# Residual gated recurrent network over 512 steps, batch 8, 512 units

A Trainium2 kernel in Tile, and a series of changes to it. Each change is traced through the code, then its result is given.

The kernel runs 512 recurrent steps; the 512 units lie as four chunks of 128 partitions, and the state sits in slot 2 of the eight rotating `hTs` tiles, eight batch rows per step. In each step TensorE adds the products of the state with `wa` and `wd` onto input terms and biases already in the PSUM banks `A`, `D` and `H` (in step 0 `xps[0]` stands in for `A`), VectorE transposes 32-by-32 blocks out of them, and ScalarE applies sigmoid and tanh. Short VectorE scans over tiles of two or three slots then combine the gates: `memory` forms the tanh argument and `update` the new state, each per half `hf` and chunk `q`. GpSimd adds `x` into `ot` for the store, while the input products of later chunks, in a Strassen-like scheme, are dealt out over the steps. The code runs under `tc.manual_schedule()`; tracked tile accesses and a few manual dependencies order the engines, and `act` drops the write-after-write edge to the last write under the same key.

## The reference

~~~python
import numpy as np
import jax
import jax.numpy as jnp
def _softmax(x, axis=-1):
    return jax.nn.softmax(x, axis=axis)
def _gelu(x):
    return jax.nn.gelu(x, approximate=True)
def _silu(x):
    return jax.nn.silu(x)
def _sigmoid(x):
    return jax.nn.sigmoid(x)
def _layernorm(x, axis=-1, eps=1e-05):
    m = jnp.mean(x, axis=axis, keepdims=True)
    v = jnp.var(x, axis=axis, keepdims=True)
    return (x - m) / jnp.sqrt(v + eps)
def _scatter_add(tgt, idx, src, axis=0):
    return tgt.at[idx].add(src)
def _segment_sum(src, seg, n):
    return jax.ops.segment_sum(src, seg, n)
kernel_name = 'mk_cond_resid_d1_seqx_r2_0a40cd'
def setup_inputs(seed: int=0):
    np.random.seed(seed)
    _w = jnp.asarray
    def _rec_inputs():
        import jax
        import jax.numpy as jnp
        _rk = jax.random.key(seed)
        x = -0.000125 + 0.9999 * jax.random.normal(jax.random.fold_in(_rk, 1), (8, 512, 512), jnp.float32)
        _lenS = 512 - jax.random.randint(jax.random.fold_in(_rk, 7), (8,), 0, max(1, 512 // 4) + 1, jnp.int32)
        _lenS2 = 512 - jax.random.randint(jax.random.fold_in(_rk, 8), (8,), 0, max(1, 512 // 4) + 1, jnp.int32)
        cond_1024 = -0.00493535 + 1.00056 * jax.random.normal(jax.random.fold_in(_rk, 11), (8, 512), jnp.float32)
        return (x, cond_1024)
    x, cond_1024 = _rec_inputs()
    def _L0_cond_setup():
        import jax, jax.numpy as jnp
        import numpy as np
        INPUT_DIM = 512
        LATENT_DIM = 512
        key = jax.random.key(seed)
        ks = jax.random.split(key, 8)
        B, T = (64, 256)
        concat_dim = INPUT_DIM + LATENT_DIM
        s = lambda fan_in: 1.0 / np.sqrt(fan_in)
        return {'x': jax.random.normal(ks[0], (B, T, INPUT_DIM), dtype=jnp.float32), 'h0': jax.random.normal(ks[1], (B, LATENT_DIM), dtype=jnp.float32), 'w_W': jax.random.uniform(ks[2], (concat_dim, 2 * LATENT_DIM), jnp.float32, -s(concat_dim), s(concat_dim)), 'w_b': jax.random.uniform(ks[3], (2 * LATENT_DIM,), jnp.float32, -s(concat_dim), s(concat_dim)), 'wx_W': jax.random.uniform(ks[4], (INPUT_DIM, LATENT_DIM), jnp.float32, -s(INPUT_DIM), s(INPUT_DIM)), 'wx_b': jax.random.uniform(ks[5], (LATENT_DIM,), jnp.float32, -s(INPUT_DIM), s(INPUT_DIM)), 'wh_W': jax.random.uniform(ks[6], (LATENT_DIM, LATENT_DIM), jnp.float32, -s(LATENT_DIM), s(LATENT_DIM)), 'wh_b': jax.random.uniform(ks[7], (LATENT_DIM,), jnp.float32, -s(LATENT_DIM), s(LATENT_DIM))}
    _L0_cond_all = _L0_cond_setup()
    _L0_cond_in = {k: v for k, v in _L0_cond_all.items() if k in ('w_W', 'w_b', 'wx_W', 'wx_b', 'wh_W', 'wh_b')}
    del _L0_cond_all
    return {'x': x, 'cond_1024': cond_1024, 'L0_cond_w_W': _L0_cond_in['w_W'], 'L0_cond_w_b': _L0_cond_in['w_b'], 'L0_cond_wx_W': _L0_cond_in['wx_W'], 'L0_cond_wx_b': _L0_cond_in['wx_b'], 'L0_cond_wh_W': _L0_cond_in['wh_W'], 'L0_cond_wh_b': _L0_cond_in['wh_b']}
def reference(x, cond_1024, L0_cond_w_W, L0_cond_w_b, L0_cond_wx_W, L0_cond_wx_b, L0_cond_wh_W, L0_cond_wh_b):
    import jax
    import jax.numpy as jnp
    def _L0_cond_ref(x, h0, w_W, w_b, wx_W, wx_b, wh_W, wh_b):
        import jax, jax.numpy as jnp
        import numpy as np
        INPUT_DIM = 512
        LATENT_DIM = 512
        xT = jnp.swapaxes(x, 0, 1)
        def step(h, x_t):
            fused = jax.nn.sigmoid(jnp.concatenate([x_t, h], axis=-1) @ w_W + w_b)
            hidden_state, output_state = jnp.split(fused, 2, axis=-1)
            memory_state = x_t @ wx_W + wx_b + hidden_state * (h @ wh_W + wh_b)
            h_new = output_state * h + (1.0 - output_state) * jnp.tanh(memory_state)
            return (h_new, h_new)
        _, hs = jax.lax.scan(step, h0, xT)
        return jnp.swapaxes(hs, 0, 1)
    x = x + _L0_cond_ref(x, cond_1024, L0_cond_w_W, L0_cond_w_b, L0_cond_wx_W, L0_cond_wx_b, L0_cond_wh_W, L0_cond_wh_b)
    return x
_drawn_inputs = setup_inputs
def setup_inputs(seed=0):
    import zlib
    import numpy as np
    out = dict(_drawn_inputs(seed))
    spreads = {}
    factors = {'L0_cond_w_b': 25.789, 'L0_cond_wx_b': 2.765, 'L0_cond_wh_b': 5.617}
    for name, (base, spread) in spreads.items():
        noise = np.random.default_rng([zlib.crc32(name.encode()), seed]).standard_normal(out[name].shape)
        drawn = base * np.exp(spread * noise) if base else spread * noise
        out[name] = jnp.asarray(drawn.astype(out[name].dtype))
    for name, factor in factors.items():
        out[name] = (out[name] * factor).astype(out[name].dtype)
    return out
~~~

## The kernel

This version passes the check below.

~~~python
from contextlib import ExitStack
import concourse.bass as bass
import concourse.tile as tile
from concourse import mybir
from concourse._compat import with_exitstack
F32 = mybir.dt.float32
BF16 = mybir.dt.bfloat16
AF = mybir.ActivationFunctionType
ALU = mybir.AluOpType
PSUM = bass.MemoryType.PSUM
P = 128
NQ = 4
GS = 4
B = 8
HU = 64
DVE_FILL = 23
IDLE = 5
LAST = 4
SYNC = mybir.DependencyInfo(mybir.DependencyClass.Sync, mybir.DependencyReason.DATA)
ORDER = "A0 A1 A2 A3 D0 D1 D2 D3 H2 H3"
FIRST = "A0 A1 x A2 x x A3 H0 H1 H2 H3 x D0 D1 D2 D3"
BANKS = {"A": 256, "D": 128, "H": 64}
HALF = 192
BL = 96
STAGES = (2, 5, 3, 1, 6, 7, 4)
FRESH = (2, 5, 1)
ORDERS = ("ABCD", "ABDC", "ABCD", "ABCD", "ABDC", "ABCD", "CDAB")
PASS = {
    "A": (0, ((1, 0, 0), (2, 0, 0)), HALF),
    "B": (0, ((5, HALF, 0), (4, HALF, 0)), HALF),
    "C": (1, ((6, 0, 0), (7, BL, 0)), HALF),
    "D": (1, ((3, HALF, 0), (3, 0, BL)), BL),
}
WIDE = (384, 288)
FCOL = (0, 384, 768, 960, 576, 1152, 192)
PIECE = (((0, 384), (384, 672)), ((960, 1344), (672, 960)))
LEAD = 17
AHEAD = (
    (((), ""), ((0,), "AD"), ((1, 2, 3), "H")),
    (((0,), "A"), ((1,), "D"), ((2, 3), "H")),
    (((0,), "A"), ((1, 2, 3), "D"), ((), "H")),
    (((0,), "A"), ((1, 2), "D"), ((3,), "H")),
)
PLAIN = (5, 6, 7, 8, 9, 14)
DONE = (5, 9, 14)
COLS = slice(64, 448)
SC = slice(128, 512)
XP = {"A": slice(0, 256), "X": slice(256, 384), "D": slice(384, 512), "H": slice(512, 576)}
@with_exitstack
def tile_cond_rnn_residual(
    ctx: ExitStack,
    tc: tile.TileContext,
    x: bass.AP,
    xh: bass.AP,
    wx_d: bass.AP,
    wa_d: bass.AP,
    wd_d: bass.AP,
    wd3_d: bass.AP,
    out: bass.AP,
    TC: int,
):
    nc = tc.nc
    NCH = x.shape[0]
    T = NCH * TC
    NG = T // GS
    const = ctx.enter_context(tc.tile_pool(name="const", bufs=1))
    xin_p = ctx.enter_context(tc.tile_pool(name="xin", bufs=4))
    out_p = ctx.enter_context(tc.tile_pool(name="outp", bufs=3))
    work = ctx.enter_context(tc.tile_pool(name="work", bufs=4))
    psum = ctx.enter_context(tc.tile_pool(name="psum", bufs=1, space=PSUM))
    xins = {}
    NX = NQ * TC * B // 2
    head = const.tile([P, 512 + NX + NQ * B], F32, name="head")
    nc.sync.dma_start(out=head, in_=xh)
    bias = head[:, :512]
    hin = head[:, 512 + NX :].rearrange("p (k b) -> p k b", k=NQ)
    def load_x(c, half=slice(0, 2), ks=slice(0, NQ)):
        if c < NCH:
            if c not in xins:
                xins[c] = xin_p.tile([P, 2, NQ, TC * B // 2], F32, tag="xin", name=f"xin_{c}")
            nc.sync.dma_start(
                out=xins[c][:, half, ks],
                in_=x[c].rearrange("p (e k n) -> p e k n", e=2, k=NQ)[:, half, ks],
            )
    def x_of(c, k, t, n):
        e, t = divmod(t, TC // 2)
        if c == 0 and e == 0:
            first = head[:, 512 : 512 + NX].rearrange("p (k n) -> p k n", k=NQ)
            return first[:, k, t * B : (t + n) * B]
        return xins[c][:, e, k, t * B : (t + n) * B]
    wx = const.tile([P, NQ, NQ, 384], F32, name="wx")
    for k in range(NQ):
        nc.sync.dma_start(out=wx[:, k], in_=wx_d[k])
        if k == 0:
            load_x(0, 1)
    wa = const.tile([P, NQ, NQ, 256], F32, name="wa")
    for k in range(NQ):
        nc.sync.dma_start(out=wa[:, k], in_=wa_d[k])
        if k == 0:
            load_x(1, slice(0, 1))
    wd = const.tile([P, NQ, NQ, 128], F32, name="wd")
    nc.sync.dma_start(out=wd[:, :3], in_=wd_d)
    nc.sync.dma_start(out=wd[:, 3], in_=wd3_d)
    load_x(1, slice(1, 2))
    def pair(n, name, rows, slots):
        return const.tile([P, 2, rows, slots], F32, name=name).rearrange("p c n s -> p n c s")
    NH = 2 * GS
    hTs = [const.tile([P, 2, 2, 32, 3], F32, name=f"hT{i}") for i in range(NH)]
    hT = [[t_[:, hf].rearrange("p c n s -> p n c s") for t_ in hTs] for hf in range(2)]
    md0 = [[pair(n, f"md0{n}{i}", 32, m) for i in range(2)] for n, m in (("A", 2), ("B", 3))]
    md1 = [[pair(n, f"md1{n}{i}", 32, m) for i in range(2)] for n, m in (("A", 2), ("B", 3))]
    hd0 = [[pair(n, f"hd0{n}{i}", m, 3) for i in range(2)] for n, m in (("A", B), ("B", 32))]
    zeros = const.tile([P, 512], F32, name="zeros")
    nc.vector.memset(zeros, 0.0)
    none = const.tile([P, 128], BF16, name="none")
    nc.vector.memset(none, 0.0)
    nc.scalar.activation(const.tile([P, 1], F32, name="table"), zeros[:, :1], AF.Sigmoid)
    for n, t_ in enumerate(hd0[0] + hd0[1] + md0[0] + md0[1] + hT[0] + hT[1] + md1[1]):
        (nc.vector if n < DVE_FILL else nc.gpsimd).memset(t_, 0.0)
    for t_ in md0[1]:
        nc.gpsimd.memset(t_[:, :, :, 1], 1.0)
    for t_ in hd0[0] + hd0[1]:
        nc.gpsimd.memset(t_[:, :, :, 1], -1.0)
    idle = const.tile([P, IDLE], F32, name="idle")
    tw = const.tile([P, 4, 2, NQ, HALF], F32, name="tw")
    ti = const.tile([P, 7, 4, 2, HALF], F32, name="ti")
    so = [const.tile([P, 4, 2, 2, 32], F32, name=f"so{q}") for q in range(2)]
    si = [const.tile([P, 7, 4, 32], F32, name=f"si{q}") for q in range(2)]
    off = [const.tile([P, 7 * BL], F32, name=f"off{b}") for b in range(2)]
    ee = [const.tile([P, 7 * BL], F32, name=f"ee{n}") for n in range(3)]
    ff = [const.tile([P, 7 * HALF], F32, name=f"ff{n}") for n in range(2)]
    tt = const.tile([P, 7 * BL], F32, name="tt")
    xs = [const.tile([P, 576], F32, name=f"xs{n}") for n in range(4)]
    def state(hf, i, slot=2):
        s = i % GS
        return hT[hf][i % NH][:, B * s : B * s + B, :, slot]
    ctx.enter_context(tc.manual_schedule())
    whole = [{n: psum.tile([P, 512], F32, name=f"{n}{q}") for n in BANKS} for q in range(2)]
    banks = [{n: whole[q][n][:, :w] for n, w in BANKS.items()} for q in range(2)]
    xps = [psum.tile([P, 512], F32, name=f"xp{q}") for q in range(2)]
    def mm(out_, lhsT, rhs, start=False):
        nc.tensor.matmul(
            out_, lhsT, rhs, start=start, stop=False, skip_group_check=True
        )
    for t_ in xps + [whole[1]["H"], whole[1]["A"]] + list(banks[0].values()):
        mm(t_, none, none[:, :1].broadcast_to([P, t_.shape[1]]), start=True)
    for n in range(2):
        mm(whole[1]["D"], zeros[:, :128], zeros, start=n == 0)
    def bank_of(g):
        return {2: whole[1]["H"], 3: whole[1]["A"], 4: whole[1]["D"]}.get(g, xps[g % 2])
    def x_pass(g, k, at=slice(0, 384)):
        c, t0 = divmod(g * GS, TC)
        for j in range(NQ):
            mm(
                bank_of(g)[32 * j : 32 * j + 32, COLS][:, at],
                x_of(c, k, t0, GS),
                wx[:, k, j, at],
            )
    def weight_sum(n, k=slice(0, 2), j=slice(0, NQ)):
        a, b = [
            (wx_of(0, 1), wx_of(0, 0)),
            (wx_of(1, 1), tw[:, 0]),
            (wx_of(1, 1), wx_of(0, 1)),
            (wx_of(1, 0), tw[:, 1]),
        ][n]
        at = (slice(0, P), k, j)
        nc.vector.tensor_tensor(tw[:, n][at], a[at], b[at], ALU.subtract)
    def wx_of(kh, nh):
        return wx[:, 2 * kh : 2 * kh + 2, :, HALF * nh : HALF * nh + HALF]
    for t_ in off:
        nc.gpsimd.memset(t_, 0.0)
    for t_ in xs:
        nc.gpsimd.memset(t_[:, :64], 0.0)
    for t_ in xs[1:] + xs[:1]:
        nc.gpsimd.tensor_copy(t_[:, 64:128], bias[:, :64])
        nc.gpsimd.tensor_copy(t_[:, 512:], bias[:, 448:])
    c0 = COLS.start
    for b in range(2):
        rows = slice(64 * b, 64 * b + 64)
        nc.gpsimd.tensor_copy(off[b][:64, :HALF], bias[rows, c0 : c0 + HALF])
        nc.gpsimd.tensor_tensor(
            off[b][:64, HALF : 2 * HALF],
            bias[rows, c0 + HALF : c0 + 2 * HALF],
            bias[rows, c0 : c0 + HALF],
            ALU.subtract,
        )
    for hf in range(2):
        for slot in (0, 2):
            nc.vector.tensor_copy(
                state(hf, 0, slot), hin[:, 2 * hf : 2 * hf + 2].rearrange("p c b -> p b c")
            )
    written = {}
    def act(key, out_, in_, func, **kw):
        inst = nc.scalar.activation(out_, in_, func, **kw).ins
        if key in written:
            tc.declare_no_dep(inst, written[key], reason="ordered through VectorE")
        written[key] = inst
        return inst
    def seed(g):
        at = COLS if g else slice(0, 512)
        nc.scalar.copy(bank_of(g)[:, at], bias[:, at])
    def passes(*todo):
        for v in todo:
            x_pass(*v)
            yield
    def keep(g):
        nc.scalar.copy(xs[g % GS][:, SC], bank_of(g)[:, COLS])
    def source(g, c0, c1):
        return xs[g % GS][:, c0:c1] if g else xps[0][:, c0 - 64 : c1 - 64]
    def spread(g, names):
        for n in names:
            skip = 64 if n == "A" and not g else 0
            nc.scalar.copy(banks[g % 2][n][:, skip:], source(g, XP[n].start + skip, XP[n].stop))
    def turn_x(g, e):
        c0 = XP["X"].start + 32 * e
        nc.vector.transpose(md1[e // 2][g % 2][:, :, e % 2, 1 + e // 2], source(g, c0, c0 + 32))
    def block(at, k, b, j=slice(0, 2)):
        j = slice(2 * b + j.start, 2 * b + j.stop)
        if at < 2:
            return wx[:, 2 * at + k, j, :HALF]
        if at == 2:
            return wx[:, 2 + k, j, HALF:]
        return tw[:, at - 3, k, j]
    def inner_weight(n, p, j=slice(0, 2)):
        a, b = [
            (block(p, 0, 1, j), block(p, 0, 0, j)),
            (block(p, 1, 1, j), ti[:, p, 0, j]),
            (block(p, 1, 1, j), block(p, 0, 1, j)),
            (block(p, 1, 0, j), ti[:, p, 1, j]),
        ][n]
        nc.vector.tensor_tensor(ti[:, p, n, j], a, b, ALU.subtract)
    def x_block(c, r, kh):
        return xins[c][:, :, 2 * kh : 2 * kh + 2, 32 * r : 32 * r + 32]
    def x_sum(c, n):
        t_ = so[c % 2]
        a, b, op = [
            (x_block(c, 1, 0), x_block(c, 1, 1), ALU.add),
            (t_[:, 0], x_block(c, 0, 0), ALU.subtract),
            (x_block(c, 0, 0), x_block(c, 1, 0), ALU.subtract),
            (x_block(c, 0, 1), t_[:, 1], ALU.subtract),
        ][n]
        nc.gpsimd.tensor_tensor(t_[:, n], a, b, op)
    def inner_x(c, n, p):
        def z(e, k):
            if p == 0:
                return xins[c][:, e, k::2, :32]
            if p == 2:
                return xins[c][:, e, 2 + k, 32:64]
            return so[c % 2][:, :, e, k]
        at = {0: slice(0, 2), 2: 2, 3: slice(3, 7)}[p]
        t_ = si[c % 2]
        a, b, op = [
            (z(1, 0), z(1, 1), ALU.add),
            (t_[:, at, 0], z(0, 0), ALU.subtract),
            (z(0, 0), z(1, 0), ALU.subtract),
            (z(0, 1), t_[:, at, 1], ALU.subtract),
        ][n]
        nc.gpsimd.tensor_tensor(t_[:, at, n], a, b, op)
    def x_sums(c):
        jobs = [(x_sum, c, n) for n in range(4)]
        return jobs + [(inner_x, c, n, p) for n in range(4) for p in (0, 2, 3)]
    def left(c, p, q):
        xr, kh = {1: (0, 0), 2: (0, 1), 4: (1, 1)}.get(p, (None, None))
        at = {1: 0, 2: 1, 4: 2, 5: 3, 6: 4, 7: 5, 3: 6}[p]
        if q in (3, 5, 6, 7):
            return si[c % 2][:, at, {5: 0, 6: 1, 7: 2, 3: 3}[q]]
        e, k = {1: (0, 0), 2: (0, 1), 4: (1, 1)}[q]
        if xr is None:
            return so[c % 2][:, at - 3, e, k]
        return x_block(c, xr, kh)[:, e, k]
    def right(p, q, j):
        at = {1: 0, 2: 1, 3: 2, 5: 3, 6: 4, 7: 5, 4: 6}[p]
        if q > 3:
            return ti[:, at, {5: 0, 6: 1, 7: 2, 4: 3}[q], j]
        k, b = {1: (0, 0), 2: (1, 0), 3: (1, 1)}[q]
        return block(at, k, b)[:, j]
    def products(c):
        fresh = set()
        for q, order in zip(STAGES, ORDERS):
            if q in FRESH:
                fresh = {0, 1}
            for name in order:
                bank, sides, w = PASS[name]
                at = 0
                while at < w:
                    n = yield
                    to = min(w, at + BL * n)
                    for h, (p, c0, w0) in enumerate(sides):
                        for j in range(2):
                            r0 = 64 * h + 32 * j
                            mm(
                                xps[bank][r0 : r0 + 32, c0 + at : c0 + to],
                                left(c, p, q),
                                right(p, q, j)[:, w0 + at : w0 + to],
                                start=bank in fresh,
                            )
                    fresh.discard(bank)
                    yield (to - at) // BL
                    at = to
    def drain(q, bank):
        at = slice(0, 384) if bank == 0 else slice(384, 672)
        e, b = {1: (0, 0), 6: (0, 1), 7: (1, 1), 4: (1, 0)}.get(q, (0, 0))
        own, moved = (slice(*PIECE[h][bank]) for h in (b, 1 - b))
        here, there = (slice(64 * h, 64 * h + 64) for h in (b, 1 - b))
        with_ = {2: off[0], 5: off[1], 3: off[1], 1: ee[0], 6: ee[2], 7: ee[1], 4: off[0]}[q]
        to = {2: ee[0], 5: ee[1], 3: ee[2], 6: tt, 4: tt}.get(q)
        to = ff[e][:, own] if to is None else to[:, at]
        nc.vector.tensor_tensor(to, xps[bank][:, : WIDE[bank]], with_[:, at], ALU.add)
        if q in (6, 4):
            nc.sync.dma_start(out=ff[e][here, own], in_=to[here])
        if q in (1, 6, 7, 4):
            nc.sync.dma_start(out=ff[e][here, moved], in_=to[there])
    def result(e, n):
        f = [ff[e][:, v : v + HALF] for v in FCOL]
        y = [[xs[2 * e + r][:, SC.start + HALF * v : SC.start + HALF * v + HALF] for v in range(2)] for r in range(2)]
        to, a, b = [
            (f[1], f[0], f[1]),
            (f[2], f[1], f[2]),
            (y[0][0], f[3], f[0]),
            (f[4], f[4], f[6]),
            (y[0][1], f[4], f[1]),
            (y[1][0], f[5], f[2]),
            (y[1][1], f[6], f[2]),
        ][n]
        nc.gpsimd.tensor_tensor(to, a, b, ALU.add)
    def take(it, n=None):
        while n is None or n > 0:
            if next(it, it) is it:
                return
            n = None if n is None else n - 1
    def x_side():
        for c in range(2, NCH):
            yield from products(c)
    def deal(it, n):
        while n > 0 and next(it, it) is None:
            n -= it.send(n)
    for g in range(5):
        seed(g)
    take(passes(*[(g, k) for k in range(NQ) for g in range(2 if k == NQ - 1 else 4)], (4, 0)))
    later = x_side()
    first = {
        1: passes((2, 3), (4, 1), (3, 3), (4, 2), (4, 3)),
        4: passes(
            *[(g, k, slice(b, b + BL)) for g in range(5, 8) for k in range(NQ) for b in range(0, 384, BL)]
        ),
    }
    weight_sum(0, slice(0, 1))
    weight_sum(0, slice(1, 2))
    for n in (2, 1, 3):
        weight_sum(n, slice(0, 1))
    spread(0, "HDA")
    keep(1)
    seed(5)
    for n in (2, 1, 3):
        if n == 3:
            for e in range(NQ):
                turn_x(0, e)
        weight_sum(n, slice(1, 2))
    for p in range(3):
        inner_weight(0, p)
    jobs, late = {}, {}
    def at_step(i, *todo):
        jobs.setdefault(i, []).extend(todo)
    halves = [(n, p, h) for n in (0, 2, 1, 3) for p in range(7) for h in range(2) if n or p > 4]
    for at in range(0, len(halves), 3):
        for n, p, h in halves[at : at + 3]:
            todo = late.setdefault(at // 3, [])
            if h and todo and todo[-1][:2] == (n, p):
                todo[-1] = (n, p, slice(0, 2))
            else:
                todo.append((n, p, slice(h, h + 1)))
    drains = {}
    for c in range(2, NCH):
        w0 = TC * c - LEAD
        sums = x_sums(c)
        for n, q in enumerate(sums):
            late_one = n == len(sums) - 1
            at_step(w0 - 9 + n // 2 if c == 2 else w0 + 1 if late_one else w0 - 11 + (n + 1) // 2, q)
        unit = 0
        for q, order in zip(STAGES, ORDERS):
            for name in order:
                unit += PASS[name][2] // BL
                if name in (order[1], order[3]):
                    w = min((unit - 1) // 3, TC - 1)
                    drains.setdefault(w0 + w, []).append((q, PASS[name][0]))
        for e, w, jobs_ in ((0, 13, ((0, 3), (2, 4), (1,), (5, 6))), (1, 18, ((0, 3), (1, 2), (4, 5), (6,)))):
            for m, todo in enumerate(jobs_):
                at_step(w0 + w + m, *[(result, e, n) for n in todo])
    pool_done = {}
    for i in range(T):
        g, s = divmod(i, GS)
        c, t = divmod(i, TC)
        ps = banks[g % 2]
        if c > 0 and t in (1, 4, 7, 10):
            e, k = divmod(t // 3, 2)
            load_x(c + 3, slice(e, e + 1), slice(2 * k, 2 * k + 2))
        if t == 0:
            ot = out_p.tile([P, TC, NQ, B], F32, tag="ot", name=f"ot_{c}")
        k_ = 0
        for n in (ORDER if i else FIRST).split():
            if n == "x":
                take(first[1], 1)
                if k_ == 0:
                    keep(2)
                k_ += 1
                continue
            bank, k = n[0], int(n[1])
            hs = hT[k // 2][i % NH][:, :, k % 2, 2]
            to, w_ = {
                "A": (ps["A"], wa) if k < 2 else (ps["A"][:, 64:], wa[:, :, :, 64:]),
                "D": (ps["D"], wd),
                "H": (ps["H"], wa[:, :, :, :64]),
            }[bank]
            if bank == "A" and i == 0:
                to, w_ = xps[0][:, :HALF], wa[:, :, :, 64:]
            for j in range(NQ):
                mm(to[32 * j : 32 * j + 32, :], hs, w_[:, k, j])
        if i == 0:
            take(first[1])
        elif i <= PLAIN[-1]:
            take(first[4], 3 + (i in PLAIN))
        else:
            deal(later, 4 if (i + LEAD) % TC == TC - 1 else 3)
        rows = slice(B * s, B * s + B)
        s1 = (i + 1) % GS
        def scan(c_, out_, d0, d1):
            return nc.vector.tensor_tensor_scan(
                *[t_[:, :, c_].rearrange("p n c s -> p (n c s)") for t_ in (out_, d0, d1)],
                0.0,
                ALU.mult,
                ALU.add,
            ).ins
        pa = ps["A"][:, HU:] if i else xps[0][:, :HALF]
        raw = {"h": (pa[:, :HU], ps["H"]), "z": (pa[:, HU : 2 * HU],), "r": (pa[:, 2 * HU :], ps["D"][:, HU:])}
        def turned(n, hf):
            t_ = work.tile([P, 2, 32], F32, tag=f"t{n}{hf}", name=f"t{n}{hf}_{i}")
            inst = nc.vector.transpose(t_.rearrange("p c n -> p (c n)"), raw[n][hf]).ins
            return t_[:, :, rows], inst
        h_done = [None, None]
        tr = work.tile([P, 2, 32], F32, tag="tr0", name=f"tr0_{i}")
        def turn_r(q):
            nc.vector.transpose(tr[:, q], raw["r"][0][:, 32 * q : 32 * q + 32])
            act(
                ("r", 0, q, g % 2, s),
                md0[0][g % 2][:, rows, q : q + 1, 1].rearrange("p n c -> p c n"),
                tr[:, q : q + 1, rows],
                AF.Sigmoid,
            )
        def turn_h(hf):
            inst = nc.vector.transpose(
                md1[hf][g % 2][:, :, :, hf].rearrange("p n c -> p c n"), raw["h"][hf]
            ).ins
            h_done[hf] = inst
            if hf == 0 and i + 1 - NH in pool_done:
                tc.add_manual_dep(inst, pool_done[i + 1 - NH].name, SYNC)
        def settle(hf):
            inst = nc.vector.memset(idle[:, IDLE - 2 + hf : IDLE - 1 + hf], 0.0).ins
            tc.add_manual_dep(inst, h_done[hf].name, SYNC)
        def turn_z():
            tz, _ = turned("z", 0)
            settle(0)
            act(
                ("zc", i % 2),
                hd0[0][i % 2][:, :, :, 2].rearrange("p n c -> p c n"),
                tz,
                AF.Sigmoid,
                scale=-1.0,
            )
        def turn_r_b():
            t_, _ = turned("r", 1)
            for q in range(2):
                act(
                    ("r", 1, q, g % 2, s),
                    md0[1][g % 2][:, rows, q : q + 1, 2].rearrange("p n c -> p c n"),
                    t_[:, q : q + 1],
                    AF.Sigmoid,
                )
            sz = work.tile([P, HU], F32, tag="sz", name=f"sz_{i}")
            act(("sz", i % 4), sz, ps["D"][:, :HU], AF.Sigmoid, scale=-1.0)
            return sz
        def turn_sz(sz):
            done = [
                nc.vector.transpose(hd0[1][i % 2][:, :, q, 2], sz[:, 32 * q : 32 * q + 32]).ins
                for q in range(2)
            ]
            mark = nc.vector.memset(idle[:, IDLE - 3 : IDLE - 2], 0.0).ins
            tc.add_manual_dep(mark, done[0].name, SYNC)
        def turn_part():
            nc.vector.transpose(md1[1][g % 2][:, :, :, 0].rearrange("p n c -> p c n"), ps["A"][:, :HU])
        ms = [
            work.tile([P, 2, B, 2 + hf], F32, tag=f"m{hf}", name=f"m{hf}_{i}").rearrange("p c n s -> p n c s")
            for hf in range(2)
        ]
        def memory(hf, q):
            c_ = slice(q, q + 1)
            scan(c_, ms[hf], md0[hf][g % 2][:, rows], md1[hf][g % 2][:, rows])
            act(("n", hf, q, i % NH), state(hf, i, 1)[:, :, c_], ms[hf][:, :, c_, 1 + hf], AF.Tanh)
        def update(hf, q):
            new = hT[hf][(i + 1) % NH][:, B * s1 : B * s1 + B]
            z_ = hd0[hf][i % 2][:, rows] if hf else hd0[hf][i % 2]
            return scan(slice(q, q + 1), new, z_, hT[hf][i % NH][:, rows])
        turn_r(0)
        turn_h(0)
        turn_r(1)
        turn_z()
        memory(0, 0)
        if i:
            turn_part()
        memory(0, 1)
        if i == 0:
            for p in (3, 4):
                inner_weight(0, p)
        sz = turn_r_b()
        update(0, 0)
        turn_h(1)
        update(0, 1)
        settle(1)
        if i == 0:
            seed(6)
        memory(1, 0)
        if i == T - 1:
            nc.gpsimd.tensor_tensor(
                ot[:, t, :2, :].rearrange("p c n -> p n c"),
                x_of(c, slice(0, 2), t, 1).rearrange("p c n -> p n c"),
                state(0, T),
                ALU.add,
            )
        memory(1, 1)
        turn_sz(sz)
        update(1, 0)
        update(1, 1)
        for hf in range(2):
            act(("h", hf, (i + 1) % NH), state(hf, i + 1, 0), state(hf, i + 1), AF.Copy)
        if i < 2:
            load_x(i + 2)
        if i == 0:
            keep(3)
            keep(4)
        for d in drains.get(i, ()):
            drain(*d)
        if i < 3:
            spread(1, "HDA"[i])
            turn_x(1, i)
            if i == 2:
                turn_x(1, 3)
        elif i > 3 and 0 < s and g + 1 < NG:
            es, names = AHEAD[(g + 1) % 4][s - 1]
            for e in es:
                turn_x(g + 1, e)
            spread(g + 1, names)
        if i in DONE:
            keep(5 + DONE.index(i))
        if i == 6:
            seed(7)
        for w in late.get(i, ()):
            inner_weight(*w)
        for n in range(IDLE - 3):
            nc.vector.memset(idle[:, n : n + 1], 0.0)
        def add(hf, engine):
            return engine.tensor_tensor(
                ot[:, t, 2 * hf : 2 * hf + 2, :].rearrange("p c n -> p n c"),
                x_of(c, slice(2 * hf, 2 * hf + 2), t, 1).rearrange("p c n -> p n c"),
                state(hf, i + 1),
                ALU.add,
            ).ins
        def store(t0):
            n = NQ * B
            nc.sync.dma_start(
                out=out[c][:, n * t0 : n * (t + 1)],
                in_=ot[:, t0 : t + 1].rearrange("p t k b -> p (t k b)"),
            )
        if i == T - 1:
            add(1, nc.vector)
            store(TC - LAST)
            continue
        pool_done[i + 1] = nc.gpsimd.tensor_tensor(
            ot[:, t],
            x_of(c, slice(0, NQ), t, 1),
            hTs[(i + 1) % NH][:, :, :, B * s1 : B * s1 + B, 2].rearrange("p h c n -> p (h c) n"),
            ALU.add,
        ).ins
        for job, *args in jobs.get(i, ()):
            job(*args)
        if s == GS - 1:
            store(t - LAST + 1)
        if t == TC - 1:
            xins.pop(c)
_OUTS = [((8, 512, 512), "float32")]
def kernel(**inputs):
    import numpy as _np
    import concourse.bacc as _bacc
    import concourse.tile as _tile
    from concourse import mybir as _mybir
    from concourse.bass_utils import run_bass_kernel_spmd as _run
    f = {k: _np.ascontiguousarray(v) for k, v in inputs.items()}
    x = f["x"]
    Bn, T, D = x.shape
    TC = 16
    NCH = T // TC
    c_ = _np.ascontiguousarray
    def units(a):
        a = a.reshape((4, 4, 32) + a.shape[1:])
        a = _np.moveaxis(a, 1, 2)
        return a.reshape((128, 4) + a.shape[3:])
    w, wxm, whm = f["L0_cond_w_W"], f["L0_cond_wx_W"], f["L0_cond_wh_W"]
    wb_, wxb, whb = f["L0_cond_w_b"], f["L0_cond_wx_b"], f["L0_cond_wh_b"]
    def quads(a):
        return a.reshape(-1, 4, 128)
    def cat(*parts):
        return _np.concatenate([quads(a)[:, :, u] for a, u in parts], 2)
    half_a, half_b, both = slice(0, 64), slice(64, 128), slice(0, 128)
    r, z = w[:, :512], w[:, 512:]
    def chunks(a):
        return c_(units(a).swapaxes(0, 1))
    wx_d = chunks(cat((z[:D], half_a), (r[:D], half_a), (wxm, both), (z[:D], half_b), (r[:D], half_b)))
    wa_d = chunks(cat((whm, half_b), (whm, half_a), (z[D:], half_a), (r[D:], half_a)))
    wd = units(cat((z[D:], half_b), (r[D:], half_b)))
    wd_d, wd3_d = c_(wd[:, :3]), c_(wd[:, 3])
    rb, zb = wb_[:512], wb_[512:]
    bias_d = (
        cat((whb, half_a), (zb, half_a), (rb, half_a), (wxb, both), (zb, half_b), (rb, half_b), (whb, half_b))[0]
    )
    xd = units(_np.moveaxis(x, 2, 0))
    xd = xd.reshape(128, 4, Bn, NCH, 2, TC // 2).transpose(3, 0, 4, 1, 5, 2)
    xd = c_(xd).reshape(NCH, 128, 4 * TC * Bn)
    h0 = units(f["cond_1024"].T).reshape(128, 4 * Bn)
    xh_d = c_(_np.concatenate([_np.repeat(bias_d, 32, 0), xd[0, :, : 2 * TC * Bn], h0], 1))
    nc = _bacc.Bacc("TRN2", target_bir_lowering=False, num_devices=1)
    arrays, args = {}, []
    for name, a in (
        ("x", xd), ("xh", xh_d), ("wx", wx_d), ("wa", wa_d), ("wd", wd_d), ("wd3", wd3_d),
    ):
        arrays[f"in_{name}_dram"] = a
        args.append(
            nc.dram_tensor(f"in_{name}_dram", a.shape, _mybir.dt.from_np(a.dtype), kind="ExternalInput").ap()
        )
    args.append(nc.dram_tensor("out_0_dram", xd.shape, _mybir.dt.float32, kind="ExternalOutput").ap())
    with _tile.TileContext(nc) as tc:
        tile_cond_rnn_residual(tc, *args, TC)
    o = _run(nc, [arrays], core_ids=[0]).results[0]["out_0_dram"]
    o = o.reshape(NCH, 4, 32, TC, 4, Bn).transpose(5, 0, 3, 1, 4, 2)
    return c_(o).reshape(Bn, T, D)
~~~

## The check

Each version is built for the chip and then run in the instruction-level simulator with its race detector on. The run must end, and the outputs must be finite and agree with the reference within bounds. A version can fail by a data race (a PSUM bank conflict among them), a semaphore race, a deadlock, NaN or inf, wrong values, a read of memory that it has not written, or a refusal by the build. The simulator fills memory that was never written with NaN and refuses most reads of bytes that still belong to an earlier tile. Tile gives a tile its slot at its first write; tiles of one tag take their slots in the order in which the code first writes them, while other ready work may be reordered; a deadlock over slots is found when the kernel is built.

## Change 1, to the kernel above

~~~diff
--- before.py
+++ after.py
@@ -437,21 +437,26 @@
             inst = nc.vector.transpose(t_.rearrange("p c n -> p (c n)"), raw[n][hf]).ins
             return t_[:, :, rows], inst
         h_done = [None, None]
-        tr = work.tile([P, 2, 32], F32, tag="tr0", name=f"tr0_{i}")
-        def turn_r(q):
-            nc.vector.transpose(tr[:, q], raw["r"][0][:, 32 * q : 32 * q + 32])
+        def turn_r():
+            tr, _ = turned("r", 0)
             act(
-                ("r", 0, q, g % 2, s),
-                md0[0][g % 2][:, rows, q : q + 1, 1].rearrange("p n c -> p c n"),
-                tr[:, q : q + 1, rows],
+                ("r", 0, g % 2, s),
+                md0[0][g % 2][:, rows, :, 1].rearrange("p n c -> p c n"),
+                tr,
                 AF.Sigmoid,
             )
         def turn_h(hf):
+            if hf:
+                for q in range(2):
+                    at = slice(32 * q, 32 * q + 32)
+                    inst = nc.vector.transpose(md1[1][g % 2][:, :, q, 1], raw["h"][1][:, at]).ins
+                    h_done[1] = h_done[1] or inst
+                return
             inst = nc.vector.transpose(
-                md1[hf][g % 2][:, :, :, hf].rearrange("p n c -> p c n"), raw["h"][hf]
+                md1[0][g % 2][:, :, :, 0].rearrange("p n c -> p c n"), raw["h"][0]
             ).ins
-            h_done[hf] = inst
-            if hf == 0 and i + 1 - NH in pool_done:
+            h_done[0] = inst
+            if i + 1 - NH in pool_done:
                 tc.add_manual_dep(inst, pool_done[i + 1 - NH].name, SYNC)
         def settle(hf):
             inst = nc.vector.memset(idle[:, IDLE - 2 + hf : IDLE - 1 + hf], 0.0).ins
@@ -499,15 +504,14 @@
             new = hT[hf][(i + 1) % NH][:, B * s1 : B * s1 + B]
             z_ = hd0[hf][i % 2][:, rows] if hf else hd0[hf][i % 2]
             return scan(slice(q, q + 1), new, z_, hT[hf][i % NH][:, rows])
-        turn_r(0)
+        turn_r()
         turn_h(0)
-        turn_r(1)
         turn_z()
         memory(0, 0)
+        memory(0, 1)
         if i:
             turn_part()
-        memory(0, 1)
-        if i == 0:
+        else:
             for p in (3, 4):
                 inner_weight(0, p)
         sz = turn_r_b()
~~~

The change merges the two `turn_r` calls into one transpose and one activation, splits the second-half `turn_h` transpose in two, and moves `turn_part` behind `memory(0, 1)`. Two things are to be checked: whether `memory(1, 1)` reads `md1[1]` only after the second transpose, with `h_done[1]` naming the first, and whether the merged write of `md0[0]` stays ordered under its new `act` key.

`turn_h(1)` now issues two VectorE transposes, the first into `md1[1][g % 2][:, :, 0, 1]` from columns 0-31 of `ps["H"]`, the second into chunk 1 from columns 32-63. `h_done[1] or inst` keeps the first, so the memset in `settle(1)` waits on that one alone. The scan in `memory(1, 1)` takes `slice(1, 2)` and reads the second's bytes, so the tracked read-after-write edge on `md1[1]` runs from the second transpose whatever `h_done` holds. The moved `turn_part()` fills slot 0 ahead of both `memory(1, q)` scans.

`turn_r` writes `md0[0][g % 2][:, rows, :, 1]`, two chunks by eight rows, in one `act`. Those bytes depend on `g % 2` and `s`, exactly the key `("r", 0, g % 2, s)`, so `declare_no_dep` names the write of eight steps earlier and drops only that edge. The scans that read the earlier write precede this step's transpose on VectorE, and that transpose feeds this `act`; the write-after-read edge from those scans also stays tracked. Both `memory(0, q)` scans depend on the single activation.

Verdict: it passes the check.

Result: the version passed the check.

## Change 2, on top of change 1

~~~diff
--- before.py
+++ after.py
@@ -483,13 +483,12 @@
             sz = work.tile([P, HU], F32, tag="sz", name=f"sz_{i}")
             act(("sz", i % 4), sz, ps["D"][:, :HU], AF.Sigmoid, scale=-1.0)
             return sz
-        def turn_sz(sz):
-            done = [
-                nc.vector.transpose(hd0[1][i % 2][:, :, q, 2], sz[:, 32 * q : 32 * q + 32]).ins
-                for q in range(2)
-            ]
+        z_done = []
+        def turn_sz(sz, q):
+            z_done.append(nc.vector.transpose(hd0[1][i % 2][:, :, q, 2], sz[:, 32 * q : 32 * q + 32]).ins)
+        def settle_z():
             mark = nc.vector.memset(idle[:, IDLE - 3 : IDLE - 2], 0.0).ins
-            tc.add_manual_dep(mark, done[0].name, SYNC)
+            tc.add_manual_dep(mark, z_done[0].name, SYNC)
         def turn_part():
             nc.vector.transpose(md1[1][g % 2][:, :, :, 0].rearrange("p n c -> p c n"), ps["A"][:, :HU])
         ms = [
@@ -517,7 +516,6 @@
         sz = turn_r_b()
         update(0, 0)
         turn_h(1)
-        update(0, 1)
         settle(1)
         if i == 0:
             seed(6)
@@ -529,9 +527,11 @@
                 state(0, T),
                 ALU.add,
             )
+        turn_sz(sz, 0)
         memory(1, 1)
-        turn_sz(sz)
+        settle_z()
         update(1, 0)
+        turn_sz(sz, 1)
         update(1, 1)
         for hf in range(2):
             act(("h", hf, (i + 1) % NH), state(hf, i + 1, 0), state(hf, i + 1), AF.Copy)
~~~

The change splits `turn_sz` into one call per chunk, moves its marker memset into `settle_z`, and takes out the `update(0, 1)` line after `turn_h(1)`. Two things are to be checked: whether `update(1, 1)` scans `hd0[1]` only after `turn_sz(sz, 1)` has landed, and whether every chunk of `hT` that the next step reads is written by an `update` call in each step.

`turn_sz(sz, 1)` transposes into `hd0[1][i % 2][:, :, 1, 2]` on VectorE and stands on the line before `update(1, 1)`, whose scan reads chunk 1 of that tile. The Trainium skill's page "VectorE: DVE Perf Modes" says that such neighbours need a semaphore; the tracked read-after-write edge supplies it. `settle_z` names `z_done[0]`, the chunk-0 write that `update(1, 0)` reads. This place holds.

Slot 2 of `hT` carries the state. After the start-up writes only the scan in `update(hf, q)` fills it; `act` writes slots 0 and 1. A step now calls `update(0, 0)`, `update(1, 0)` and `update(1, 1)`, so slot 2 of chunk 1 of `hT[0]` has no writer after start-up. It keeps the zeros of `memset(t_, 0.0)`, and in rows 0-7 of `hTs[0]` the initial state from `hin`, met again at every state index divisible by 8. These bytes are written and finite. Matmuls `A1` and `D1` multiply the stale chunk, and GpSimd adds it to `x` in `ot`: a quarter of the output units takes a stale state, and through the products the other units go wrong too.

Verdict: it gives wrong values.

Result: the version gave wrong values.

~~~text
output 0 (8, 512, 512): relative error 2.163e-01 (under 2e-2 is asked for); farthest at (4, 159, 183): -4.146425247192383 for -0.054651081562042236
~~~

## Change 3, on top of change 1

~~~diff
--- before.py
+++ after.py
@@ -446,17 +446,11 @@
                 AF.Sigmoid,
             )
         def turn_h(hf):
-            if hf:
-                for q in range(2):
-                    at = slice(32 * q, 32 * q + 32)
-                    inst = nc.vector.transpose(md1[1][g % 2][:, :, q, 1], raw["h"][1][:, at]).ins
-                    h_done[1] = h_done[1] or inst
-                return
             inst = nc.vector.transpose(
-                md1[0][g % 2][:, :, :, 0].rearrange("p n c -> p c n"), raw["h"][0]
+                md1[hf][g % 2][:, :, :, hf].rearrange("p n c -> p c n"), raw["h"][hf]
             ).ins
-            h_done[0] = inst
-            if i + 1 - NH in pool_done:
+            h_done[hf] = inst
+            if hf == 0 and i + 1 - NH in pool_done:
                 tc.add_manual_dep(inst, pool_done[i + 1 - NH].name, SYNC)
         def settle(hf):
             inst = nc.vector.memset(idle[:, IDLE - 2 + hf : IDLE - 1 + hf], 0.0).ins
@@ -483,13 +477,12 @@
             sz = work.tile([P, HU], F32, tag="sz", name=f"sz_{i}")
             act(("sz", i % 4), sz, ps["D"][:, :HU], AF.Sigmoid, scale=-1.0)
             return sz
-        def turn_sz(sz):
-            done = [
-                nc.vector.transpose(hd0[1][i % 2][:, :, q, 2], sz[:, 32 * q : 32 * q + 32]).ins
-                for q in range(2)
-            ]
+        z_done = []
+        def turn_sz(sz, q):
+            z_done.append(nc.vector.transpose(hd0[1][i % 2][:, :, q, 2], sz[:, 32 * q : 32 * q + 32]).ins)
+        def settle_z():
             mark = nc.vector.memset(idle[:, IDLE - 3 : IDLE - 2], 0.0).ins
-            tc.add_manual_dep(mark, done[0].name, SYNC)
+            tc.add_manual_dep(mark, z_done[0].name, SYNC)
         def turn_part():
             nc.vector.transpose(md1[1][g % 2][:, :, :, 0].rearrange("p n c -> p c n"), ps["A"][:, :HU])
         ms = [
@@ -517,11 +510,11 @@
         sz = turn_r_b()
         update(0, 0)
         turn_h(1)
-        update(0, 1)
         settle(1)
         if i == 0:
             seed(6)
         memory(1, 0)
+        update(0, 1)
         if i == T - 1:
             nc.gpsimd.tensor_tensor(
                 ot[:, t, :2, :].rearrange("p c n -> p n c"),
@@ -529,9 +522,11 @@
                 state(0, T),
                 ALU.add,
             )
+        turn_sz(sz, 0)
         memory(1, 1)
-        turn_sz(sz)
+        settle_z()
         update(1, 0)
+        turn_sz(sz, 1)
         update(1, 1)
         for hf in range(2):
             act(("h", hf, (i + 1) % NH), state(hf, i + 1, 0), state(hf, i + 1), AF.Copy)
~~~

The change restores the single `turn_h` transpose, splits `turn_sz` into one call per chunk with `settle_z` as marker, and moves `update(0, 1)` behind `memory(1, 0)`. Two things are to be checked: whether `update(0, 1)` still precedes every reader of its chunk of `state(0, i + 1)`, and whether `update(1, 1)` scans `hd0[1]` only after `turn_sz(sz, 1)` has landed.

`update(0, 1)` writes chunk 1 of `hT[0][(i + 1) % NH]`. Its readers are the `AF.Copy` activation under `("h", hf, (i + 1) % NH)`, the GpSimd addition into `ot`, matmuls `A1` and `D1` and the `update(0, 1)` of the next step, and on the last step the addition over `state(0, T)`. All stand below the call's new line, the last-step addition directly below it, so each gets a tracked read-after-write edge. `memory(1, 0)`, now ahead of the call, writes `ms[1]` and slot 1 of `hT[1][i % NH]`; the call reads `hT[0][i % NH]`, the other half of that tile, and writes the next tile, so the two share no bytes.

`turn_sz(sz, 0)` fills slot 2 of chunk 0 of `hd0[1][i % 2]` and `turn_sz(sz, 1)` that of chunk 1. Of this tile `update(1, 0)` reads only chunk 0, behind the memset of `settle_z`, which waits on `z_done[0]`; the list is new in each step. `update(1, 1)` follows `turn_sz(sz, 1)` immediately. The Trainium skill's page "VectorE: DVE Perf Modes" says that such neighbours need a semaphore, and the tracked edge on `hd0[1]` supplies it.

Verdict: it passes the check.

Result: the version passed the check.
